# A change to a kernel

A Trainium2 kernel in raw Bass. Each change is traced through the code before it is run; then its result is given, and at the end why.

## The inputs

From the reference program:

~~~python
kernel_name = 'mk_adj_ffn_d1_adj_r2_ca9358'
_drawn_inputs = setup_inputs
def setup_inputs(seed: int=0):
    np.random.seed(seed)
    _w = jnp.asarray
    def _rec_inputs():
        import jax
        import jax.numpy as jnp
        _gk = jax.random.key(seed)
        x = -0.0002928 + 1 * jax.random.normal(jax.random.fold_in(_gk, 1), (64, 128, 128), jnp.float32)
        _w = (1.0 + jnp.arange(128, dtype=jnp.float32)) ** (-0.5)
        _w = _w / _w.mean()
        _pij = jnp.clip(0.015625 * _w[:, None] * _w[None, :], 0.0, 1.0)
        _a = jax.random.uniform(jax.random.fold_in(_gk, 2), (64, 128, 128)) < _pij
        _af = _a.astype(jnp.float32)
        adj = _af
        return (x, adj)
    x, adj = _rec_inputs()
    def _L0_gnn_setup():
        import jax, jax.numpy as jnp
        import numpy as np
        ALPHA = 0.2
        NEG = -9000000000000000.0
        key = jax.random.key(seed)
        k1, k2, k3, k4 = jax.random.split(key, 4)
        B, N, F_in, F_out = (8, 1024, 128, 128)
        x = jax.random.normal(k1, (B, N, F_in), dtype=jnp.float32)
        adj = (jax.random.uniform(k2, (B, N, N)) < 0.05).astype(jnp.float32)
        W = jax.random.normal(k3, (F_in, F_out), jnp.float32) * (1.414 * np.sqrt(2.0 / (F_in + F_out)))
        a = jax.random.normal(k4, (2 * F_out, 1), jnp.float32) * (1.414 * np.sqrt(2.0 / (2 * F_out + 1)))
        return {'input': x, 'adj': adj, 'W': W, 'a': a}
    _L0_gnn_all = _L0_gnn_setup()
    _L0_gnn_in = {k: v for k, v in _L0_gnn_all.items() if k in ('W', 'a')}
    del _L0_gnn_all
    def _L0_ffn_setup():
        import jax, jax.numpy as jnp
        import numpy as np
        TOP_K = 2
        key = jax.random.key(seed)
        ks = jax.random.split(key, 4)
        B, L, D, H, E = (8, 2048, 128, 512, 8)
        s = 0.02
        return {'x': jax.random.normal(ks[0], (B, L, D), jnp.float32), 'Wg': jax.random.normal(ks[1], (D, E), jnp.float32) * s, 'bg': jnp.zeros((E,), jnp.float32), 'W1': jax.random.normal(ks[2], (E, D, H), jnp.float32) * s, 'b1': jnp.zeros((E, H), jnp.float32), 'W2': jax.random.normal(ks[3], (E, H, D), jnp.float32) * s, 'b2': jnp.zeros((E, D), jnp.float32)}
    _L0_ffn_all = _L0_ffn_setup()
    _L0_ffn_in = {k: v for k, v in _L0_ffn_all.items() if k in ('Wg', 'bg', 'W1', 'b1', 'W2', 'b2')}
    del _L0_ffn_all
    return {'x': x, 'adj': adj, 'L0_gnn_W': _L0_gnn_in['W'], 'L0_gnn_a': _L0_gnn_in['a'], 'L0_ffn_Wg': _L0_ffn_in['Wg'], 'L0_ffn_bg': _L0_ffn_in['bg'], 'L0_ffn_W1': _L0_ffn_in['W1'], 'L0_ffn_b1': _L0_ffn_in['b1'], 'L0_ffn_W2': _L0_ffn_in['W2'], 'L0_ffn_b2': _L0_ffn_in['b2']}
def setup_inputs(seed=0):
    import zlib
    import numpy as np
    out = dict(_drawn_inputs(seed))
    spreads = {'L0_ffn_bg': (0.0, 0.1), 'L0_ffn_b1': (0.0, 0.595), 'L0_ffn_b2': (0.0, 0.1)}
    factors = {}
    for name, (base, spread) in spreads.items():
        noise = np.random.default_rng([zlib.crc32(name.encode()), seed]).standard_normal(out[name].shape)
        drawn = base * np.exp(spread * noise) if base else spread * noise
        out[name] = jnp.asarray(drawn.astype(out[name].dtype))
    for name, factor in factors.items():
        out[name] = (out[name] * factor).astype(out[name].dtype)
    return out
~~~

## The kernel

This version passes the check below. Parts that the changes do not touch are left out, as marked.

~~~python
from contextlib import ExitStack
import concourse.bass as bass
from concourse import mybir
ALU = mybir.AluOpType
ACT = mybir.ActivationFunctionType
AX = mybir.AxisListType
F32 = mybir.dt.float32
F32R = mybir.dt.float32r
BF16 = mybir.dt.bfloat16
I32 = mybir.dt.int32
P = 128
ALPHA = 0.2
NEG = -9000000000000000.0
EPS = 1e-5
LOW = -3.0e38
def gat_moe(nc, x, adj, W, a, Wg, bg, W1, b1, W2, b2, out):
    B, N, D = x.shape
    E, _, H = W1.shape
    T = B * N
    G = 4
    NB = B // G
    C = H // P
    K = 2
    SLOTS = -(-(T * K // P + E - 1) // 8) * 8
# ... lines 25 to 28 left out
    with ExitStack() as ctx:
        def sb(name, shape, dt=F32):
            return ctx.enter_context(nc.sbuf_tensor(name, shape, dt))
        def sem(name):
            return ctx.enter_context(nc.semaphore(name))
        tok_dram = nc.dram_tensor("tok_dram", (T, D), F32, kind="Internal").ap()
        y_dram = nc.dram_tensor("y_dram", (K * T + SLOTS * P, D), F32, kind="Internal").ap()
        b_dram = nc.dram_tensor("b_dram", (2, E * D), F32R, kind="Internal").ap()
        tok_store = tok_dram.rearrange("(b g n) d -> b n g d", g=G, n=N)
        y_load = y_dram[0:K * T, :].rearrange("(k b g n) d -> b k n g d", k=K, g=G, n=N)
        bank = [ctx.enter_context(nc.psum_tensor(f"bank{i}", [P, 512], F32)) for i in range(8)]
        ident = sb("ident", [P, P])
# ... lines 41 to 50 left out
        HALF = H // 2
# ... lines 52 to 61 left out
        x_ring = sb("x_ring", [P, 2, G, D])
# ... lines 63 to 67 left out
        rstd = sb("rstd", [P, 2, G])
# ... lines 69 to 71 left out
        back = sb("back", [P, 2, G])
# ... lines 73 to 75 left out
        minus1 = sb("minus1", [P, G])
        xn = sb("xn", [P, 2, G, D])
        xnT = sb("xnT", [P, G, N])
        h_sb = sb("h_sb", [P, 2, G, D + 1])
        edges = sb("edges", [P, 2, 2, G])
        alone = sb("alone", [P, 2, 2, G])
        leaky = sb("leaky", [P, 2, G])
        shift = sb("shift", [P, 2, G])
        expo = sb("expo", [P, 2, G])
        weigh = sb("weigh", [P, 5, G])
        att_a = sb("att_a", [P, G])
        att_b = sb("att_b", [P, G])
        act_h = sb("act_h", [P, 2, H])
# ... lines 89 to 96 left out
        GROUPS = K * B
# ... lines 98 to 102 left out
        QUAD = 4
# ... lines 104 to 126 left out
        HOT = 4
# ... lines 128 to 137 left out
        y_row = sb("y_row", [P, SLOTS], I32)
        gidx = [sb(f"gidx{i}", [P, 1], I32) for i in range(4)]
        yidx = [sb(f"yidx{i}", [P, 1], I32) for i in range(4)]
# ... lines 141 to 143 left out
        hT_hi = sb("hT_hi", [P, 2, H], F32R)
        hT_lo = sb("hT_lo", [P, 2, H], F32R)
        y_sb = [exp_u[:, i, :] for i in range(4)]
        AHEAD = 4
# ... lines 148 to 161 left out
        stat_step, rstd_step, normed = sem("stat_step"), sem("rstd_step"), sem("normed")
        xT_done, xT_copied = sem("xT_done"), sem("xT_copied")
        h_done, h_copied = sem("h_done"), sem("h_copied")
        mask_made, counted = sem("mask_made"), sem("counted")
        soft_step, soft_exp, att_done = sem("soft_step"), sem("soft_exp"), sem("att_done")
# ... lines 167 to 179 left out
        back_made, back2_made = sem("back_made"), sem("back2_made")
# ... lines 181 to 183 left out
        gidx_set, yidx_set = sem("gidx_set"), sem("yidx_set")
        gathered = [sem(f"gathered{i}") for i in range(4)]
        scattered = [sem(f"scattered{i}") for i in range(4)]
        gT_done, gT_high, gT_low = sem("gT_done"), sem("gT_high"), sem("gT_low")
        pre_done, gelu_done = sem("pre_done"), sem("gelu_done")
        biased = sem("biased")
        hT_done, hT_high, hT_low_done = sem("hT_done"), sem("hT_high"), sem("hT_low_done")
        y_done, y_copied = sem("y_done"), sem("y_copied")
        y_rows_in = [[sem(f"y{k}_in{i}") for i in range(AHEAD)] for k in range(K)]
        gates_made, y1_gated = sem("gates_made"), sem("y1_gated")
        first_added, both_added = sem("first_added"), sem("both_added")
        out_sent = [sem(f"out_sent{i}") for i in range(AHEAD)]
        HEAD, SOFT = 4, 11
        def attention_steps(eng, step, before_last=None):
            def at(i):
                step(i // 2, i % 2, lambda k: 0 <= i - k < NB)
            for i in range(6):
                at(i)
            with eng.Fori(3, NB // 2) as q:
                for r in range(2):
                    step(q, r, lambda k: True)
            for i in range(NB, NB + 4):
                at(i)
            if before_last:
                before_last()
            for i in range(NB + 4, NB + 6):
                at(i)
        def batch(q, r, k):
            e = (r - k) % 2
            turn = q + (r - k - e) // 2
            return turn * 2 + e, e, turn
        def slot_steps(eng, step):
            def at(i):
                step(i // 8, i % 8, lambda k: 0 <= i - k < SLOTS)
            for i in range(8):
                at(i)
            with eng.Fori(1, SLOTS // 8) as q:
                for r in range(8):
                    step(q, r, lambda k: True)
            for i in range(SLOTS, SLOTS + 7):
                at(i)
        def slot(q, r, k):
            m = (r - k) % 8
            octet = q + (r - k - m) // 8
            return octet * 8 + m, m % 4, octet * 2 + m // 4
        def hot_steps(eng, step):
            QUADS = GROUPS // QUAD
            for r in range(HOT):
                step(r, r, r == 0, False)
            with eng.Fori(1, QUADS // HOT - 1) as q:
                for r in range(HOT):
                    step(q * HOT + r, r, False, False)
            for r in range(HOT):
                step(QUADS - HOT + r, r, False, r == HOT - 1)
        def wait(eng, semaphore, value):
            if not isinstance(value, int) or value > 0:
                eng.wait_ge(semaphore, value)
        def expert_of(t, e):
            return t[bass.ds(e, 1)].rearrange("o a b -> (o a) b")
        def one(t, e):
            v = t[:, bass.ds(e, 1)]
            return v.rearrange("p o h -> p (o h)") if len(v.shape) == 3 else v.rearrange("p o c k d -> p (o c) k d")
        def flat(ap):
            return ap.rearrange("p g d -> p (g d)")
        def some(t, j):
            return t[:, bass.ds(j * G, G), :]
        def dram(t, j):
            return t[bass.ds(j, 1)].rearrange("o n g d -> (o n) g d")
# ... lines 252 to 254 left out
            def load(q, r, has):
                if has(0):
                    j, e, turn = batch(q, r, 0)
                    wait(sp, normed, j - 1)
                    sp.dma_start(x_ring[:, e], dram(x_dram, j)).then_inc(ring_in[e], 16)
                if has(5):
                    j, e, turn = batch(q, r, 5)
                    sp.wait_ge(normed2, j + 1)
                    sp.dma_start(dram(tok_store, j), xn2[:, e]).then_inc(tok_out[e], 16)
                    sp.dma_start(some(x_all, j), x2_ring[:, e]).then_inc(x2_kept[e], 16)
                if has(0):
                    j, e, turn = batch(q, r, 0)
                    wait(sp, x_in[e], turn * 16)
                    sp.dma_start(some(x_all, j), dram(x_dram, j)).then_inc(x_in[e], 16)
                    wait(sp, mask_made, j - 1)
                    sp.dma_start(adj_ring[:, e], dram(adj_dram, j)).then_inc(adj_in[e], 16)
                if has(0):
                    wait(sp, w_low, j - 1)
                    sp.dma_start(w_raw[:, e, 0, :], expert_of(W1, turn)[:, e * HALF:(e + 1) * HALF]
                                 ).then_inc(w_in[e], 16)
                    sp.dma_start(w_raw[:, e, 1, :].rearrange("p (c d) -> p c d", d=D),
                                 expert_of(W2, turn).rearrange("(c p) d -> p c d", p=P)[:, e * C // 2:(e + 1) * C // 2, :]
                                 ).then_inc(w_in[2 + e], 16)
# ... lines 278 to 290 left out
            def fetch(q, r):
                for k in range(K):
                    sp.dma_start(y_in[k][:, r], y_load[bass.ds(q * AHEAD + r, 1), k].rearrange("o n g d -> (o n) g d")
                                 ).then_inc(y_rows_in[k][r], 16)
            def send(q, r, more):
                j = q * AHEAD + r
                sp.wait_ge(both_added, j + 1)
                if more:
                    fetch(q + 1, r)
                wait(sp, out_sent[r], q * 16)
                sp.dma_start(dram(out_dram, j), some(x_all, j)).then_inc(out_sent[r], 16)
# ... lines 302 to 313 left out
        def _(pool):
# ... lines 315 to 326 left out
            def step(q, r, has):
                if has(0):
                    j, e, turn = batch(q, r, 0)
                    wait(pool, normed, j - 1)
                    pool.wait_ge(stat_step, 2 * j + 2)
                    pool.nop(nofuse=True)
                    pool.tensor_tensor(mv[:, e, :, 1], mv[:, e, :, 1], eps[:], ALU.add).then_inc(rstd_step, 1)
                    pool.wait_ge(rstd_step, 2 * j + 1)
                    pool.tensor_tensor(rstd[:, e, :], mv[:, e, :, 1], half[:], ALU.pow).then_inc(rstd_step, 1)
                if has(2):
                    j, e, turn = batch(q, r, 2)
                    pool.wait_ge(x_in[e], turn * 16 + 16)
                    wait(pool, elu_made, j)
                    pool.tensor_tensor(x_less1[:], some(x_all, j), minus1[:, 0:1].unsqueeze(2).to_broadcast([P, G, D]),
                                       ALU.add).then_inc(less1_made, 1)
                if has(3):
                    j, e, turn = batch(q, r, 3)
                    wait(pool, normed2, j - 1)
                    pool.wait_ge(stat2_step, 2 * j + 2)
                    pool.tensor_tensor(mv2[:, e, :, 1], mv2[:, e, :, 1], eps[:], ALU.add).then_inc(rstd2_step, 1)
                    pool.wait_ge(rstd2_step, 2 * j + 1)
                    pool.tensor_tensor(rstd2[:, e, :], mv2[:, e, :, 1], half[:], ALU.pow).then_inc(rstd2_step, 1)
                if has(1):
                    j, e, turn = batch(q, r, 1)
                    pool.wait_ge(w_high, j + 1)
                    w1_part = slice(e * HALF, (e + 1) * HALF)
                    w2_part = slice(e * C // 2, (e + 1) * C // 2)
                    pool.tensor_tensor(one(w1_lo, turn)[:, w1_part], w_raw[:, e, 0, :],
                                       one(w1_hi, turn)[:, w1_part].bitcast(F32), ALU.subtract)
                    pool.tensor_tensor(one(w2_hl, turn)[:, w2_part, 1, :], w_raw[:, e, 1, :].rearrange("p (c d) -> p c d", d=D),
                                       one(w2_hl, turn)[:, w2_part, 0, :].bitcast(F32), ALU.subtract).then_inc(w_low, 1)
            attention_steps(pool, step)
            pool.iota(iota_q[:], pattern=[[1, P], [0, QUAD]], base=0, channel_multiplier=0,
# ... lines 360 to 376 left out
            pool.wait_ge(b_high_made, 1)
            pool.tensor_tensor(b_low[:], b_raw[:], b_high[:].bitcast(F32), ALU.subtract).then_inc(b_low_made, 1)
            pool.wait_ge(b_low_made, 1)
            pool.dma_start(b_dram[0].rearrange("(e d) -> e d", d=D), b_high[:]).then_inc(b_parted[0], 16)
# ... lines 381 to 384 left out
            def step(q, r, has):
                if has(0):
                    j, e, turn = slot(q, r, 0)
                    pool.wait_ge(gidx_set, j + 1)
                    wait(pool, gT_done, j - 3)
                    pool.nop(nofuse=True)
                    pool.indirect_dma_start(xg[e], None, tok_dram, bass.IndirectOffsetOnAxis(ap=gidx[e][:], axis=0)
                                            ).then_inc(gathered[e], 16)
                if has(6):
                    j, e, turn = slot(q, r, 6)
                    pool.wait_ge(yidx_set, j + 1)
                    pool.wait_ge(y_copied, j + 1)
                    pool.nop(nofuse=True)
                    pool.indirect_dma_start(y_dram, bass.IndirectOffsetOnAxis(ap=yidx[e][:], axis=0), y_sb[e], None
                                            ).then_inc(scattered[e], 16)
            pool.wait_ge(tokens_stored, 1)
            slot_steps(pool, step)
# ... lines 402 to 408 left out
        def _(act):
# ... lines 410 to 414 left out
            def step(q, r, has):
                if has(2):
                    j, e, turn = batch(q, r, 2)
                    act.wait_ge(soft_step, j * SOFT + HEAD)
                    act.activation(expo[:, 0, :], shift[:, 0, :], ACT.Exp)
                    act.activation(expo[:, 1, :], shift[:, 1, :], ACT.Exp, scale=-1.0).then_inc(soft_exp, 1)
                if has(3):
                    j, e, turn = batch(q, r, 3)
                    act.wait_ge(u_done, j + 1)
                    wait(act, elu_made, j)
                    act.activation(exp_u[:].rearrange("p g d -> p (g d)"), bank[5 + e][:], ACT.Exp).then_inc(u_exp, 1)
                if has(1):
                    j, e, turn = batch(q, r, 1)
                    act.wait_ge(back_made, j + 1)
                    wait(act, xT_done, j - 1)
                    for g in range(G):
                        last = act.activation(xn[:, e, g, :], x_ring[:, e, g, :], ACT.Identity,
                                              bias=back[:, e, g:g + 1], scale=rstd[:, e, g:g + 1])
                    last.then_inc(normed, 1)
                if has(1):
                    j, e, turn = batch(q, r, 1)
                    act.wait_ge(xT_done, j + 1)
                    wait(act, h_done, j)
                    act.activation(xnT[:].rearrange("p g n -> p (g n)"), bank[0][:], ACT.Copy).then_inc(xT_copied, 1)
                if has(4):
                    j, e, turn = batch(q, r, 4)
                    act.wait_ge(back2_made, j + 1)
                    wait(act, x2T_done, j - 1)
                    wait(act, tok_out[e], turn * 16)
                    for g in range(G):
                        last = act.activation(xn2[:, e, g, :], x2_ring[:, e, g, :], ACT.Identity,
                                              bias=back2[:, e, g:g + 1], scale=rstd2[:, e, g:g + 1])
                    last.then_inc(normed2, 1)
                if has(2):
                    j, e, turn = batch(q, r, 2)
                    act.wait_ge(aT_done, j + 1)
                    wait(act, u_done, j)
                    act.activation(attT.rearrange("p g n -> p (g n)"), bank[1][:], ACT.Copy).then_inc(aT_copied, 1)
                if has(1):
                    j, e, turn = batch(q, r, 1)
                    act.wait_ge(h_done, j + 1)
                    wait(act, u_done, j - 1)
                    wait(act, soft_step, (j - 2) * SOFT + 1)
                    for b in range(2):
                        last = act.activation(h_sb[:, e, 2 * b:2 * b + 2, :], bank[3 + b][:, 0:2 * (D + 1)].rearrange(
                            "p (g d) -> p g d", g=2), ACT.Copy)
                    last.then_inc(h_copied, 1)
                if has(0):
                    j, e, turn = batch(q, r, 0)
                    act.wait_ge(w_in[e], turn * 16 + 16)
                    act.activation(one(w1_hi, turn)[:, e * HALF:(e + 1) * HALF], w_raw[:, e, 0, :], ACT.Copy)
                    act.wait_ge(w_in[2 + e], turn * 16 + 16)
                    act.activation(one(w2_hl, turn)[:, e * C // 2:(e + 1) * C // 2, 0, :],
                                   w_raw[:, e, 1, :].rearrange("p (c d) -> p c d", d=D), ACT.Copy).then_inc(w_high, 1)
                if has(4):
                    j, e, turn = batch(q, r, 4)
                    act.wait_ge(x2T_done, j + 1)
                    wait(act, logit_done, j)
                    act.activation(xn2T[:].rearrange("p g n -> p (g n)"), bank[2][:], ACT.Copy).then_inc(x2T_copied, 1)
# ... lines 474 to 476 left out
            act.wait_ge(gap_made, 1)
            act.activation(gap[:], gap[:], ACT.Exp).then_inc(gap_exp, 1)
            act.wait_ge(made_c, 1)
            def hot(n, r, first, last):
                act.wait_ge(hot_made, n + 1)
                wait(act, hot_used, n - HOT + 1)
                act.activation(hot_sv[:, r, 1].rearrange("p s g -> p (s g)"), hot_s[r].rearrange("p s g -> p (s g)"),
                               ACT.Copy, scale=node[:]).then_inc(hot_scaled, 1)
# ... lines 485 to 487 left out
            def step(q, r, has):
                if has(3):
                    j, e, turn = slot(q, r, 3)
                    act.wait_ge(gT_done, j + 1)
                    wait(act, pre_done, j - 1)
                    act.activation(xg_hi[:, e % 2], bank[e % 2][:, 0:P], ACT.Copy).then_inc(gT_high, 1)
                if has(5):
                    j, e, turn = slot(q, r, 5)
                    act.wait_ge(hT_done, j + 1)
                    wait(act, y_done, j - 1)
                    act.activation(hT_hi[:, e % 2], bank[4 + e % 2][:], ACT.Copy).then_inc(hT_high, 1)
                if has(4):
                    j, e, turn = slot(q, r, 4)
                    act.wait_ge(biased, j + 1)
                    act.activation(act_h[:, e % 2], act_h[:, e % 2], ACT.Gelu).then_inc(gelu_done, 1)
            slot_steps(act, step)
            act.wait_ge(gates_made, 1)
# ... lines 505 to 513 left out
        def _(dve):
            dve.wait_ge(const_in, 80)
            dve.tensor_tensor(a_sum[:], a_both[:, 0:1], a_both[:, 1:2], ALU.add).then_inc(a_summed, 1)
            def step(q, r, has):
                head, tail = [], []
                if has(2):
                    j2, e2, turn2 = batch(q, r, 2)
                    w = [weigh[:, k, :] for k in range(5)]
                    head = [
                        lambda: dve.tensor_copy(leaky[:, 0, :], h_sb[:, e2, :, D]),
                        lambda: dve.scalar_tensor_tensor(leaky[:, 1, :], leaky[:, 0, :], ALPHA, leaky[:, 0, :], ALU.mult, ALU.max),
                        lambda: dve.tensor_scalar(shift[:, 0, :], leaky[:, 1, :], -NEG, 0.0, ALU.add, ALU.min),
                        lambda: dve.tensor_scalar(shift[:, 1, :], leaky[:, 1, :], -NEG, 0.0, ALU.add, ALU.max),
                    ]
                    tail = [
                        lambda: dve.tensor_tensor(expo[:], expo[:], alone[:, e2], ALU.max),
                        lambda: dve.tensor_tensor(weigh[:, 0:2, :], expo[:], edges[:, e2], ALU.mult),
                        lambda: dve.tensor_tensor(w[2], w[0], w[1], ALU.add),
                        lambda: dve.reciprocal(w[3], w[2]),
# ... lines 533 to 535 left out
                    ]
                if has(0):
                    j0, e0, turn0 = batch(q, r, 0)
                    dve.wait_ge(ring_in[e0], turn0 * 16 + 16)
                    dve.nop(nofuse=True)
                for n in range(4):
                    if head:
                        dve.wait_ge(*((h_copied, j2 + 1) if n == 0 else (soft_step, j2 * SOFT + min(n, 2))))
                        head[n]().then_inc(soft_step, 1)
                    if has(0):
                        last = dve.bn_stats(stats[:, n, :], x_ring[:, e0, n, :])
                        if n == G - 1:
                            last.then_inc(stat_step, 1)
                if has(4):
                    j4, e4, turn4 = batch(q, r, 4)
                    dve.wait_ge(rstd2_step, 2 * j4 + 2)
                    dve.scalar_tensor_tensor(back2[:, e4, :], mv2[:, e4, :, 0], -1.0, rstd2[:, e4, :], ALU.mult, ALU.mult
                                             ).then_inc(back2_made, 1)
                if has(0):
                    dve.wait_ge(stat_step, 2 * j0 + 1)
                    dve.nop(nofuse=True)
                for n in range(7):
                    if tail:
                        if n == 0:
                            dve.wait_ge(soft_exp, j2 + 1)
                        elif n != 4:
                            dve.wait_ge(soft_step, j2 * SOFT + HEAD + n)
                        tail[n]().then_inc(soft_step, 1)
                    if has(0) and n < G:
                        last = dve.bn_aggr(mv[:, e0, n, :], stats[:, n, :])
                        if n == G - 1:
                            last.then_inc(stat_step, 1)
                if has(2):
                    dve.wait_ge(soft_step, j2 * SOFT + SOFT)
                    wait(dve, aT_done, j2)
                    for g in range(G):
                        last = dve.tensor_scalar(att[:, g, :], mask[:, e2, g, :], att_a[:, g:g + 1], att_b[:, g:g + 1],
# ... lines 573 to 579 left out
                if has(3):
                    j3, e3, turn3 = batch(q, r, 3)
                    dve.wait_ge(u_exp, j3 + 1)
                    dve.wait_ge(less1_made, j3 + 1)
                    dve.scalar_tensor_tensor(flat(xe[:]), flat(exp_u[:]), 1.0, flat(x_less1[:]), ALU.min, ALU.add
                                             ).then_inc(elu_made, 1)
                if has(0):
                    dve.wait_ge(adj_in[e0], turn0 * 16 + 16)
                    wait(dve, att_done, j0 - 1)
                    dve.tensor_scalar(mask[:, e0], adj_ring[:, e0], 0.0, None, ALU.is_gt).then_inc(mask_made, 1)
                if has(3):
                    dve.wait_ge(elu_made, j3 + 1)
                    wait(dve, x2_kept[e3], turn3 * 16)
                    wait(dve, normed2, j3 - 1)
                    dve.scalar_tensor_tensor(flat(x2_ring[:, e3]), bank[5 + e3][:], 0.0, flat(xe[:]), ALU.max, ALU.add
                                             ).then_inc(x2_done, 1)
                if has(0):
                    dve.wait_ge(mask_made, j0 + 1)
                    dve.tensor_reduce(edges[:, e0, 0, :], mask[:, e0], AX.X, ALU.add).then_inc(counted, 1)
                if has(3):
                    dve.wait_ge(x2_done, j3 + 1)
                    dve.nop(nofuse=True)
                    for g in range(G):
                        last = dve.bn_stats(stats2[:, g, :], x2_ring[:, e3, g, :])
                    last.then_inc(stat2_step, 1)
                if has(0):
                    dve.wait_ge(counted, j0 + 1)
                    dve.tensor_scalar(edges[:, e0, 1, :], edges[:, e0, 0, :], -1.0, float(N), ALU.mult, ALU.add)
                    dve.tensor_scalar(alone[:, e0, 0, :], edges[:, e0, 0, :], float(N), None, ALU.is_ge)
                    dve.tensor_scalar(alone[:, e0, 1, :], edges[:, e0, 0, :], 0.0, None, ALU.is_equal)
                    dve.wait_ge(rstd_step, 2 * j0 + 2)
                    dve.scalar_tensor_tensor(back[:, e0, :], mv[:, e0, :, 0], -1.0, rstd[:, e0, :], ALU.mult, ALU.mult
                                             ).then_inc(back_made, 1)
                if has(3):
                    dve.wait_ge(stat2_step, 2 * j3 + 1)
                    dve.nop(nofuse=True)
                    for g in range(G):
                        last = dve.bn_aggr(mv2[:, e3, g, :], stats2[:, g, :])
                    last.then_inc(stat2_step, 1)
            done = [0]
            def link(instruction):
                done[0] += 1
                instruction.then_inc(route, 1)
                dve.wait_ge(route, done[0])
            def top_two(start, end):
                graphs = slice(start, end)
                rev_all = rev[:].unsqueeze(1).to_broadcast([P, end - start, E])
                def over_experts(ap):
                    return ap.unsqueeze(2).to_broadcast([P, end - start, E])
# ... lines 629 to 639 left out
            def top_two_of_most():
                dve.wait_ge(rev_made, 1)
                dve.wait_ge(logit_copied, NB - 1)
                dve.wait_ge(xT_done, NB)
                top_two(0, B - G)
            attention_steps(dve, step, top_two_of_most)
            dve.wait_ge(logit_copied, NB)
            top_two(B - G, B)
            dve.tensor_tensor(gap[:], first[:, 1, :], first[:, 0, :], ALU.subtract).then_inc(gap_made, 1)
            dve.wait_ge(made_c, 1)
            link(dve.tensor_tensor(member, chosen[:, 0].rearrange("p b e -> p e b"), chosen[:, 1].rearrange("p b e -> p e b"), ALU.add))
            dve.tensor_tensor_scan(upto.rearrange("p e b -> p (e b)"), reset[:].rearrange("p e b -> p (e b)"),
                                   member.rearrange("p e b -> p (e b)"), 0.0, ALU.mult, ALU.add).then_inc(totals, 1)
            dve.wait_ge(totals, 1)
            dve.wait_ge(counts, 1)
# ... lines 655 to 669 left out
            def hot(n, r, first, last):
                def per(t, width):
                    return t[:, bass.ds(n * QUAD, QUAD)].unsqueeze(1).to_broadcast([P, width, QUAD])
                wait(dve, hot_used, n - HOT + 1)
                dve.tensor_tensor(hot_s[r], iota_s[:], per(pos_s, SLOTS), ALU.is_equal).then_inc(hot_made, 1)
                dve.tensor_tensor(hot_q[r], iota_q[:], per(pos_q, P), ALU.is_equal)
                dve.wait_ge(hot_made, n + 1)
                dve.tensor_tensor(hot_sv[:, r, 0], hot_s[r], per(code, SLOTS), ALU.mult).then_inc(hot_coded, 1)
            for e in range(2):
                dve.wait_ge(x2_kept[e], 16 * NB // 2)
# ... lines 680 to 685 left out
            link(dve.reciprocal(gate[:, 0, :], gate[:, 1, :]))
            dve.tensor_tensor(gate[:, 1, :], gap[:], gate[:, 0, :], ALU.mult).then_inc(gates_made, 1)
            link(dve.tensor_tensor(past, iota_sf[:].unsqueeze(1).to_broadcast([1, E - 1, SLOTS]),
                                   rows[0:1, 1, 0:E - 1].unsqueeze(2).to_broadcast([1, E - 1, SLOTS]), ALU.is_ge))
# ... lines 690 to 702 left out
            def step(q, r, has):
                if has(3):
                    j, e, turn = slot(q, r, 3)
                    dve.wait_ge(gT_high, j + 1)
                    dve.tensor_tensor(xg_lo[:, e % 2], bank[e % 2][:, 0:P], xg_hi[:, e % 2].bitcast(F32), ALU.subtract
                                      ).then_inc(gT_low, 1)
                if has(0):
                    j, e, turn = slot(q, r, 0)
                    wait(dve, gathered[e], turn * 16)
                    dve.tensor_copy(gidx[e][:], gather_row[:, bass.ds(j, 1)]).then_inc(gidx_set, 1)
                if has(6):
                    j, e, turn = slot(q, r, 6)
                    wait(dve, scattered[e], turn * 16)
                    dve.tensor_copy(yidx[e][:], y_row[:, bass.ds(j, 1)]).then_inc(yidx_set, 1)
                if has(4):
                    j, e, turn = slot(q, r, 4)
                    expert = dve.snap(expert_reg[e], min_val=0, max_val=E - 1)
                    dve.wait_ge(pre_done, j + 1)
                    wait(dve, hT_done, j - 1)
                    dve.tensor_tensor(act_h[:, e % 2], bank[2 + e % 2][:],
                                      b1_wide[:, bass.ds(expert, 1), :].rearrange("p o h -> p (o h)"), ALU.add
                                      ).then_inc(biased, 1)
                if r % 4 == 3 and has(3):
                    j, e, turn = slot(q, r, 3)
                    dve.load(expert_reg[0:4], slot_expert[0:1, bass.ds(j, 4)])
                if has(5):
                    j, e, turn = slot(q, r, 5)
                    dve.wait_ge(hT_high, j + 1)
                    dve.tensor_tensor(hT_lo[:, e % 2], bank[4 + e % 2][:], hT_hi[:, e % 2].bitcast(F32), ALU.subtract
                                      ).then_inc(hT_low_done, 1)
                if has(6):
                    j, e, turn = slot(q, r, 6)
                    dve.wait_ge(y_done, j + 1)
                    dve.tensor_reduce(y_sb[e], bank[6 + e % 2][:, 0:2 * D].rearrange("p (a d) -> p d a", a=2),
                                      AX.X, ALU.add).then_inc(y_copied, 1)
            slot_steps(dve, step)
            with dve.Fori(0, NB // AHEAD) as q:
                for r in range(AHEAD):
# ... lines 741 to 748 left out
        def _(pe):
            pe.wait_ge(ident_made, 1)
            pe.wait_ge(const_in, 80)
            pe.transpose(bank[0][:, 0:P], w_gat, ident[:]).then_inc(wT_done, 1)
            pe.wait_ge(wT_copied, 1)
            pe.wait_ge(a_summed, 1)
            pe.matmul(bank[1][:, 0:1], w_gatT[:], a_sum[:], start=True, stop=True).then_inc(ws_done, 1)
            pe.wait_ge(ws_copied, 1)
            def step(q, r, has):
                if has(5):
                    j, e, turn = batch(q, r, 5)
                    pe.wait_ge(x2T_copied, j + 1)
                    for g in range(G):
                        last = pe.matmul(bank[2][:, g * E:(g + 1) * E], xn2T[:, g, :], w_gate[:], start=True, stop=True)
                    last.then_inc(logit_done, 1)
                if has(1):
                    j, e, turn = batch(q, r, 1)
                    pe.wait_ge(normed, j + 1)
                    wait(pe, xT_copied, j)
                    for g in range(G):
                        last = pe.transpose(bank[0][:, g * N:(g + 1) * N], xn[:, e, g, :], ident[:])
                    last.then_inc(xT_done, 1)
                if has(2):
                    j, e, turn = batch(q, r, 2)
                    pe.wait_ge(att_done, j + 1)
                    wait(pe, aT_copied, j)
                    for g in range(G):
                        last = pe.transpose(bank[1][:, g * N:(g + 1) * N], att[:, g, :], ident[:])
                    last.then_inc(aT_done, 1)
                if has(1):
                    j, e, turn = batch(q, r, 1)
                    pe.wait_ge(xT_copied, j + 1)
                    wait(pe, h_copied, j)
                    for g in range(G):
                        last = pe.matmul(bank[3 + g // 2][:, g % 2 * (D + 1):(g % 2 + 1) * (D + 1)], xnT[:, g, :], w_gat_s[:],
                                         start=True, stop=True)
                    last.then_inc(h_done, 1)
                if has(4):
                    j, e, turn = batch(q, r, 4)
                    pe.wait_ge(normed2, j + 1)
                    wait(pe, logit_copied, j)
                    for g in range(G):
                        last = pe.transpose(bank[2][:, g * N:(g + 1) * N], xn2[:, e, g, :], ident[:])
                    last.then_inc(x2T_done, 1)
                if has(2):
                    j, e, turn = batch(q, r, 2)
                    pe.wait_ge(aT_copied, j + 1)
                    pe.wait_ge(h_copied, j + 1)
                    wait(pe, x2_done, j - 1)
                    for g in range(G):
                        last = pe.matmul(bank[5 + e][:, g * D:(g + 1) * D], attT[:, g, :], h_sb[:, e, g, 0:D], start=True, stop=True)
                    last.then_inc(u_done, 1)
            attention_steps(pe, step)
            pe.wait_ge(totals, 1)
# ... lines 803 to 805 left out
            def hot(n, r, first, last):
                pe.wait_ge(hot_coded, n + 1)
                pe.wait_ge(hot_scaled, n + 1)
                for g in range(QUAD):
                    mm = pe.matmul(bank[0][:, 0:2 * SLOTS], hot_q[r][:, :, g], hot_sv[:, r].rearrange("p a s g -> p (a s) g")[:, :, g],
                                   start=first and g == 0, stop=last and g == QUAD - 1)
                mm.then_inc(hot_used, 1)
# ... lines 813 to 817 left out
            expert_reg = [pe.alloc_register(f"expert{i}") for i in range(8)]
            def expert_at(r, k):
                return pe.snap(expert_reg[(r - k) % 8], min_val=0, max_val=E - 1)
            def step(q, r, has):
                if has(3):
                    j, e, turn = slot(q, r, 3)
                    pe.wait_ge(gathered[e], turn * 16 + 16)
                    wait(pe, gT_low, j - 1)
                    pe.transpose(bank[e % 2][:, 0:P], xg[e], ident[:]).then_inc(gT_done, 1)
                if has(4):
                    j, e, turn = slot(q, r, 4)
                    expert = expert_at(r, 4)
                    wait(pe, biased, j - 1)
                    pre = bank[2 + e % 2][:]
                    pe.wait_ge(gT_low, j + 1)
                    pe.matmul(pre, xg_hi[:, e % 2], w1_hi[:, bass.ds(expert, 1), :], start=True, stop=False)
                    pe.matmul(pre, xg_hi[:, e % 2], w1_lo[:, bass.ds(expert, 1), :], start=False, stop=False)
                    pe.matmul(pre, xg_lo[:, e % 2], w1_hi[:, bass.ds(expert, 1), :], start=False, stop=True).then_inc(pre_done, 1)
                if r % 4 == 3 and has(3):
                    j, e, turn = slot(q, r, 3)
                    pe.load(expert_reg[(r - 3) % 8:(r - 3) % 8 + 4], slot_expert[0:1, bass.ds(j, 4)])
                if has(5):
                    j, e, turn = slot(q, r, 5)
                    pe.wait_ge(gelu_done, j + 1)
                    wait(pe, hT_low_done, j - 1)
                    for c in range(C):
                        last = pe.transpose(bank[4 + e % 2][:, c * P:(c + 1) * P], act_h[:, e % 2, c * P:(c + 1) * P], ident[:])
                    last.then_inc(hT_done, 1)
                if has(6):
                    j, e, turn = slot(q, r, 6)
                    expert = expert_at(r, 6)
                    wait(pe, y_copied, j - 1)
                    y = bank[6 + e % 2]
                    pe.wait_ge(hT_low_done, j + 1)
                    for c in range(C):
                        pe.matmul(y[:, 0:2 * D], hT_hi[:, e % 2, c * P:(c + 1) * P],
                                  w2_hl[:, bass.ds(expert, 1), c, :, :], start=(c == 0), stop=False)
                        pe.matmul(y[:, 0:D], hT_lo[:, e % 2, c * P:(c + 1) * P],
                                  w2_hl[:, bass.ds(expert, 1), c, 0, :], start=False, stop=False)
                    pe.matmul(y[:, 0:D], ones_r[:], b2_hl[:, bass.ds(expert, 1), :], start=False, stop=True).then_inc(y_done, 1)
            slot_steps(pe, step)
_INS = ['x', 'adj', 'L0_gnn_W', 'L0_gnn_a', 'L0_ffn_Wg', 'L0_ffn_bg', 'L0_ffn_W1', 'L0_ffn_b1', 'L0_ffn_W2', 'L0_ffn_b2']
def kernel(**inputs):
# ... lines 861 to 866 left out
    for name in _INS:
        a = _np.ascontiguousarray(inputs[name])
        arrays[f"in_{name}_dram"] = a
        args.append(nc.dram_tensor(f"in_{name}_dram", a.shape, _mybir.dt.from_np(a.dtype), kind="ExternalInput").ap())
    shape = inputs['x'].shape
    args.append(nc.dram_tensor("out_0_dram", shape, _mybir.dt.float32, kind="ExternalOutput").ap())
# ... lines 873 to 876 left out
~~~

## The check

Each version is built for the chip and then run in the instruction-level simulator with its race detector on. The run must end, and the outputs must be finite and agree with the reference within bounds. A version can fail by a data race, a semaphore race, a deadlock, NaN or inf, wrong values, a read of memory that it has not written, or a refusal by the build. The simulator fills memory that was never written with NaN and refuses most reads of bytes that still belong to an earlier tile.

## Change 1, to the kernel above

~~~diff
--- before.py
+++ after.py
@@ -79,7 +79,7 @@
         h_sb = sb("h_sb", [P, 2, G, D + 1])
         edges = sb("edges", [P, 2, 2, G])
         alone = sb("alone", [P, 2, 2, G])
-        leaky = sb("leaky", [P, 2, G])
+        leaky = sb("leaky", [P, G])
         shift = sb("shift", [P, 2, G])
         expo = sb("expo", [P, 2, G])
         weigh = sb("weigh", [P, 5, G])
@@ -193,7 +193,7 @@
         gates_made, y1_gated = sem("gates_made"), sem("y1_gated")
         first_added, both_added = sem("first_added"), sem("both_added")
         out_sent = [sem(f"out_sent{i}") for i in range(AHEAD)]
-        HEAD, SOFT = 4, 11
+        HEAD, SOFT = 3, 10
         def attention_steps(eng, step, before_last=None):
             def at(i):
                 step(i // 2, i % 2, lambda k: 0 <= i - k < NB)
@@ -220,7 +220,7 @@
             with eng.Fori(1, SLOTS // 8) as q:
                 for r in range(8):
                     step(q, r, lambda k: True)
-            for i in range(SLOTS, SLOTS + 7):
+            for i in range(SLOTS, SLOTS + 8):
                 at(i)
         def slot(q, r, k):
             m = (r - k) % 8
@@ -390,8 +390,8 @@
                     pool.nop(nofuse=True)
                     pool.indirect_dma_start(xg[e], None, tok_dram, bass.IndirectOffsetOnAxis(ap=gidx[e][:], axis=0)
                                             ).then_inc(gathered[e], 16)
-                if has(6):
-                    j, e, turn = slot(q, r, 6)
+                if has(7):
+                    j, e, turn = slot(q, r, 7)
                     pool.wait_ge(yidx_set, j + 1)
                     pool.wait_ge(y_copied, j + 1)
                     pool.nop(nofuse=True)
@@ -418,19 +418,19 @@
                     act.wait_ge(soft_step, j * SOFT + HEAD)
                     act.activation(expo[:, 0, :], shift[:, 0, :], ACT.Exp)
                     act.activation(expo[:, 1, :], shift[:, 1, :], ACT.Exp, scale=-1.0).then_inc(soft_exp, 1)
+                if has(1):
+                    j, e, turn = batch(q, r, 1)
+                    act.wait_ge(back_made, j + 1)
+                    wait(act, xT_done, j - 1)
+                    for g in range(G):
+                        last = act.activation(xn[:, e, g, :], x_ring[:, e, g, :], ACT.Identity,
+                                              bias=back[:, e, g:g + 1], scale=rstd[:, e, g:g + 1])
+                    last.then_inc(normed, 1)
                 if has(3):
                     j, e, turn = batch(q, r, 3)
                     act.wait_ge(u_done, j + 1)
                     wait(act, elu_made, j)
                     act.activation(exp_u[:].rearrange("p g d -> p (g d)"), bank[5 + e][:], ACT.Exp).then_inc(u_exp, 1)
-                if has(1):
-                    j, e, turn = batch(q, r, 1)
-                    act.wait_ge(back_made, j + 1)
-                    wait(act, xT_done, j - 1)
-                    for g in range(G):
-                        last = act.activation(xn[:, e, g, :], x_ring[:, e, g, :], ACT.Identity,
-                                              bias=back[:, e, g:g + 1], scale=rstd[:, e, g:g + 1])
-                    last.then_inc(normed, 1)
                 if has(1):
                     j, e, turn = batch(q, r, 1)
                     act.wait_ge(xT_done, j + 1)
@@ -491,8 +491,8 @@
                     act.wait_ge(gT_done, j + 1)
                     wait(act, pre_done, j - 1)
                     act.activation(xg_hi[:, e % 2], bank[e % 2][:, 0:P], ACT.Copy).then_inc(gT_high, 1)
-                if has(5):
-                    j, e, turn = slot(q, r, 5)
+                if has(6):
+                    j, e, turn = slot(q, r, 6)
                     act.wait_ge(hT_done, j + 1)
                     wait(act, y_done, j - 1)
                     act.activation(hT_hi[:, e % 2], bank[4 + e % 2][:], ACT.Copy).then_inc(hT_high, 1)
@@ -520,10 +520,9 @@
                     j2, e2, turn2 = batch(q, r, 2)
                     w = [weigh[:, k, :] for k in range(5)]
                     head = [
-                        lambda: dve.tensor_copy(leaky[:, 0, :], h_sb[:, e2, :, D]),
-                        lambda: dve.scalar_tensor_tensor(leaky[:, 1, :], leaky[:, 0, :], ALPHA, leaky[:, 0, :], ALU.mult, ALU.max),
-                        lambda: dve.tensor_scalar(shift[:, 0, :], leaky[:, 1, :], -NEG, 0.0, ALU.add, ALU.min),
-                        lambda: dve.tensor_scalar(shift[:, 1, :], leaky[:, 1, :], -NEG, 0.0, ALU.add, ALU.max),
+                        lambda: dve.scalar_tensor_tensor(leaky[:], h_sb[:, e2, :, D], ALPHA, h_sb[:, e2, :, D], ALU.mult, ALU.max),
+                        lambda: dve.tensor_scalar(shift[:, 0, :], leaky[:], -NEG, 0.0, ALU.add, ALU.min),
+                        lambda: dve.tensor_scalar(shift[:, 1, :], leaky[:], -NEG, 0.0, ALU.add, ALU.max),
                     ]
                     tail = [
                         lambda: dve.tensor_tensor(expo[:], expo[:], alone[:, e2], ALU.max),
@@ -539,13 +538,13 @@
                     dve.wait_ge(ring_in[e0], turn0 * 16 + 16)
                     dve.nop(nofuse=True)
                 for n in range(4):
-                    if head:
-                        dve.wait_ge(*((h_copied, j2 + 1) if n == 0 else (soft_step, j2 * SOFT + min(n, 2))))
-                        head[n]().then_inc(soft_step, 1)
                     if has(0):
                         last = dve.bn_stats(stats[:, n, :], x_ring[:, e0, n, :])
                         if n == G - 1:
                             last.then_inc(stat_step, 1)
+                    if n < len(head):
+                        dve.wait_ge(*((h_copied, j2 + 1) if n == 0 else (soft_step, j2 * SOFT + 1)))
+                        head[n]().then_inc(soft_step, 1)
                 if has(4):
                     j4, e4, turn4 = batch(q, r, 4)
                     dve.wait_ge(rstd2_step, 2 * j4 + 2)
@@ -603,10 +602,8 @@
                         last = dve.bn_stats(stats2[:, g, :], x2_ring[:, e3, g, :])
                     last.then_inc(stat2_step, 1)
                 if has(0):
-                    dve.wait_ge(counted, j0 + 1)
-                    dve.tensor_scalar(edges[:, e0, 1, :], edges[:, e0, 0, :], -1.0, float(N), ALU.mult, ALU.add)
-                    dve.tensor_scalar(alone[:, e0, 0, :], edges[:, e0, 0, :], float(N), None, ALU.is_ge)
-                    dve.tensor_scalar(alone[:, e0, 1, :], edges[:, e0, 0, :], 0.0, None, ALU.is_equal)
+                    dve.wait_ge(counted, 2 * j0 + 1)
+                    dve.tensor_scalar(edges[:, e0, 1, :], edges[:, e0, 0, :], -1.0, float(N), ALU.mult, ALU.add).then_inc(counted, 1)
                     dve.wait_ge(rstd_step, 2 * j0 + 2)
                     dve.scalar_tensor_tensor(back[:, e0, :], mv[:, e0, :, 0], -1.0, rstd[:, e0, :], ALU.mult, ALU.mult
                                              ).then_inc(back_made, 1)
@@ -616,6 +613,9 @@
                     for g in range(G):
                         last = dve.bn_aggr(mv2[:, e3, g, :], stats2[:, g, :])
                     last.then_inc(stat2_step, 1)
+                if has(0):
+                    dve.wait_ge(counted, 2 * j0 + 2)
+                    dve.tensor_scalar(alone[:, e0], edges[:, e0, ::-1, :], 0.0, None, ALU.is_equal)
             done = [0]
             def link(instruction):
                 done[0] += 1
@@ -710,10 +710,15 @@
                     j, e, turn = slot(q, r, 0)
                     wait(dve, gathered[e], turn * 16)
                     dve.tensor_copy(gidx[e][:], gather_row[:, bass.ds(j, 1)]).then_inc(gidx_set, 1)
+                if has(7):
+                    j, e, turn = slot(q, r, 7)
+                    wait(dve, scattered[e], turn * 16)
+                    dve.tensor_copy(yidx[e][:], y_row[:, bass.ds(j, 1)]).then_inc(yidx_set, 1)
                 if has(6):
                     j, e, turn = slot(q, r, 6)
-                    wait(dve, scattered[e], turn * 16)
-                    dve.tensor_copy(yidx[e][:], y_row[:, bass.ds(j, 1)]).then_inc(yidx_set, 1)
+                    dve.wait_ge(hT_high, j + 1)
+                    dve.tensor_tensor(hT_lo[:, e % 2], bank[4 + e % 2][:], hT_hi[:, e % 2].bitcast(F32), ALU.subtract
+                                      ).then_inc(hT_low_done, 1)
                 if has(4):
                     j, e, turn = slot(q, r, 4)
                     expert = dve.snap(expert_reg[e], min_val=0, max_val=E - 1)
@@ -725,13 +730,8 @@
                 if r % 4 == 3 and has(3):
                     j, e, turn = slot(q, r, 3)
                     dve.load(expert_reg[0:4], slot_expert[0:1, bass.ds(j, 4)])
-                if has(5):
-                    j, e, turn = slot(q, r, 5)
-                    dve.wait_ge(hT_high, j + 1)
-                    dve.tensor_tensor(hT_lo[:, e % 2], bank[4 + e % 2][:], hT_hi[:, e % 2].bitcast(F32), ALU.subtract
-                                      ).then_inc(hT_low_done, 1)
-                if has(6):
-                    j, e, turn = slot(q, r, 6)
+                if has(7):
+                    j, e, turn = slot(q, r, 7)
                     dve.wait_ge(y_done, j + 1)
                     dve.tensor_reduce(y_sb[e], bank[6 + e % 2][:, 0:2 * D].rearrange("p (a d) -> p d a", a=2),
                                       AX.X, ALU.add).then_inc(y_copied, 1)
@@ -824,6 +824,13 @@
                     pe.wait_ge(gathered[e], turn * 16 + 16)
                     wait(pe, gT_low, j - 1)
                     pe.transpose(bank[e % 2][:, 0:P], xg[e], ident[:]).then_inc(gT_done, 1)
+                if has(6):
+                    j, e, turn = slot(q, r, 6)
+                    pe.wait_ge(gelu_done, j + 1)
+                    wait(pe, hT_low_done, j - 1)
+                    for c in range(C):
+                        last = pe.transpose(bank[4 + e % 2][:, c * P:(c + 1) * P], act_h[:, e % 2, c * P:(c + 1) * P], ident[:])
+                    last.then_inc(hT_done, 1)
                 if has(4):
                     j, e, turn = slot(q, r, 4)
                     expert = expert_at(r, 4)
@@ -836,16 +843,9 @@
                 if r % 4 == 3 and has(3):
                     j, e, turn = slot(q, r, 3)
                     pe.load(expert_reg[(r - 3) % 8:(r - 3) % 8 + 4], slot_expert[0:1, bass.ds(j, 4)])
-                if has(5):
-                    j, e, turn = slot(q, r, 5)
-                    pe.wait_ge(gelu_done, j + 1)
-                    wait(pe, hT_low_done, j - 1)
-                    for c in range(C):
-                        last = pe.transpose(bank[4 + e % 2][:, c * P:(c + 1) * P], act_h[:, e % 2, c * P:(c + 1) * P], ident[:])
-                    last.then_inc(hT_done, 1)
-                if has(6):
-                    j, e, turn = slot(q, r, 6)
-                    expert = expert_at(r, 6)
+                if has(7):
+                    j, e, turn = slot(q, r, 7)
+                    expert = expert_at(r, 7)
                     wait(pe, y_copied, j - 1)
                     y = bank[6 + e % 2]
                     pe.wait_ge(hT_low_done, j + 1)
~~~

### Trace

1. Hunks in diff order:
 - `leaky` shrinks from `[P, 2, G]` to `[P, G]`.
 - `HEAD, SOFT` goes from 4, 11 to 3, 10.
 - The `slot_steps` epilogue runs to SLOTS + 8.
 - Pool scatter moves from lag 6 to 7 (`yidx`, `y_sb`, `scattered`).
 - ACT `xn` activation moves ahead of the `exp_u` activation.
 - ACT `hT_hi` moves from lag 5 to 6 (banks 4, 5).
 - The DVE head drops from four operations to three; `bn_stats` now precedes each head operation.
 - `counted` rises twice per batch; `alone` becomes one operation on `edges[:, e0, ::-1, :]` at the end of the step.
 - DVE `yidx` and `y_copied` move to lag 7, `hT_lo` to lag 6 and earlier in the step.
 - PE hT transposes move to lag 6, before `pre`; `y` moves to lag 7 with `expert_at(r, 7)`.

2. Sizes: B=64, G=4, so NB=16. T=8192, T*K/P=128, plus 7 is 135, so SLOTS=136, divisible by 8. SBUF shrinks.

3. New head. Operation 0 writes `leaky[:]` from `h_sb[:, e2, :, D]`, `[P, G]` in and out, immediate ALPHA: max(0.2h, h), as before. It waits `h_copied` j2+1. Operations 1 and 2 wait `soft_step` at j2*SOFT+1 and read `leaky`. All operands are SBUF and start at partition 0, so no quadrant question arises. Rewriting `leaky` for the next batch comes after `dve.wait_ge(soft_step, j2 * SOFT + SOFT)`, which covers both readers.

4. Counts of `soft_step`. Head gives 3, the tail's seven give 10 = SOFT. For batch 0: ACT waits 3; tail n=1 waits 4, n=2 waits 5, n=3 waits 6, n=5 waits 8, n=6 waits 9, final wait 10. Batch 5: base 50, ACT at 53, end at 60. Batch 15: 150, 153, 160. Tail entries for n=4 to 6 are left out, but they are unchanged and `elif n != 4` is too. Does ACT overwrite `h_sb` too early? `wait(act, soft_step, (j - 2) * SOFT + 1)` requires head operation 0 of batch j-2, now the sole DVE reader of column D among the printed lines.

5. `bn_stats` before head. It follows the `ring_in` wait and its nop. Could it overwrite `stats` while the previous `bn_aggr` reads? In the previous step the `counted` wait depends on a DVE instruction issued after `bn_aggr`; the Trainium skill's PSUM page calls the VectorE queue strict FIFO. That earlier read is finished. With `has(0)` false, `n < len(head)` still emits three heads; with head empty it emits none.

6. `counted`. Batch 0: reduce gives 1, wait 1, `edges[...,1,:]` gives 2, wait 2. Batch 7: 15 and 16. Batch 15: 31 and 32. Both waits are on DVE, after their own increments. No other printed line waits on it.

7. `alone` values. Reversed, row 0 is `edges[1]` = N - count, row 1 is count. Row 0 tests N - count == 0, equal to the old count >= N since count never exceeds 128; row 1 tests count == 0 as before. Shapes are `[P, 2, G]` on both sides, inside the tensor: offset G, step -G, count 2. Is a negative step legal? Access patterns are step and count pairs, and the Trainium skill's SBUF page records VectorE reads with a step backwards, so hardware takes it. Whether the builder's slicing accepts `::-1` is not shown; this remains as residual risk.

8. Ordering of `alone`. It carries no increment. Batch j writes it at the end of step j; tail n=0 reads it in step j+2. In step j+1 DVE waits on `stat_step` or `soft_step` values raised by later DVE instructions. For j=0, step 1 waits `stat_step` 3. For j=15, step 16 has head for batch 14 and waits `soft_step` 141. The write is complete before the read. The earlier reader of the same half, batch j-2's tail in step j, finished at its `SOFT` wait.

9. ACT reorder at attention step i. `xn` for i-1 waits `back_made` i, raised at the end of DVE step i-1, and `xT_done` i-2, from PE step i-2. DVE step i-1 needs `u_exp` of batch i-4, given in ACT step i-1. No cycle. Did any consumer use `normed` as proof that `exp_u` was done? DVE waits `u_exp` itself before reading `exp_u`, and PE reuses bank 5+e only after `x2_done` j-1, which follows that read. `xn` half reuse is closed by `xT_done` j-1.

10. Slot loop edges. Slot 0 reaches lag 7 at i=7, in the prologue. Loop trips start at i=8, where i-7>=1. The last slot 135 reaches lag 7 at i=142; the epilogue covers 136..143, and i=143 has 143-7=136, not below SLOTS. All four engines share this helper; each `scattered` semaphore still gets 34 increments of 16.

11. Experts on PE. At r=3 registers 0..3 load for the current octet; at r=7, 4..7. Lag 7 at r=2 uses register 3 of the old octet, one step before reload. At r=3, after the load, it uses register 4, untouched. At r=6 it uses 7, reloaded at r=7; at r=7 it uses 0, loaded at r=3. At i=142, r=6 uses 7, loaded at i=135 for slot 135. Eight registers just suffice. DVE uses only lag 4, before its load, so its four registers suffice.

12. Two halves of `act_h`. At step i DVE writes slot i-4 over slot i-6. Is the transpose of i-6 complete? `wait(dve, hT_done, j - 1)` with j=i-4 demands i-5, hence slots 0..i-6. For i=20: slot 16 over slot 14, wait 15. PE performs that transpose in step 20 before `pre(16)`, and it needs `gelu_done` 15, from ACT step 18. ACT's in-place Gelu for slot 14 is ordered before the transpose by the same wait.

13. hT banks and buffers. Transposing slot 14 into bank 4 waits `hT_low_done` 13, so slot 12's reads are finished; DVE's read of it followed `hT_high`. ACT writes `hT_hi` slot 14 after `y_done` 13, so slot 12's matmuls are finished. DVE writes `hT_lo` after `hT_high` 15, inheriting that. PE `y(13)` waits `hT_low_done` 14, which implies `hT_hi` too.

14. Output side. `y(13)` into bank 7 waits `y_copied` 12, so slot 11's read is finished. DVE's `yidx` wait on `scattered[1]` with slot 13, turn 3, is 48: slots 1, 5, 9 landed, before both `yidx[1]` and `y_sb[1]` are rewritten. Only one scatter uses that semaphore at a time. Pool waits both `yidx_set` and `y_copied` at j+1.

15. Cycle check at i=20. PE: gT(17), hT(14), pre(16), y(13). ACT: gT_high(17) needs `pre_done` 16 from PE 19; hT_hi(14) needs `y_done` 13 from PE 19; gelu(16) needs biased. DVE: gT_low(17), gidx(20), yidx(13), hT_lo(14), biased(16), reduce(13). PE's pre(16) needs gT_low(16), DVE step 19; y(13) needs hT_lo(13), DVE step 19. DVE 19 ends at reduce(12), needing y(12) of PE step 19. Every edge points to an earlier step or position. Pool gather(20) needs gT_done 17, PE step 19, and its scatter needs reduce(13), which waits for no later gather.

16. Weighing. No buffer, bank, register or count is left uncovered. The riskiest new access is DVE overwriting `act_h` two slots on, closed by `wait(dve, hT_done, j - 1)`; the second is lag 7's register 3 use one step before reload, closed by program order. The reversed slice is the only open builder question. The forecast is a pass.

Verdict before the run: it passes the check (chance of passing: 86 in 100).

### Result

The version passed the check.

## Why change 1 passed

A near version failed with a data race:

~~~text
RaceCondition: Single-core race (core 0)
READ(edges) without proper synchronization with prior op WRITE(edges) which is DVE instruction #12, but this READ is only synchronized with DVE instructions through #11.
Prior Instruction I-1754 : DVE TensorScalarPtr wait:S[counted]>=1 out=[dt.float32@edges_set+4:[[16, 128], [1, 4]]] in=[dt.float32@edges_set:[[16, 128], [1, 4]], -1, 128] op0=AluOpType.mult reverse0=False op1=AluOpType.add reverse1=False apply_transpose=False is_tensor_scalar_addr=False is_scalar_tensor_tensor=False is_tensor_tensor_scan=False negate_second_output=False 
[cut]
~~~

From that version to this one (the hunks that bear on the fault; 10 others are left out):

~~~diff
--- before.py
+++ after.py
@@ -603,7 +603,6 @@
                     last.then_inc(stat2_step, 1)
                 if has(0):
-                    dve.wait_ge(counted, j0 + 1)
-                    dve.tensor_scalar(edges[:, e0, 1, :], edges[:, e0, 0, :], -1.0, float(N), ALU.mult, ALU.add)
-                    dve.tensor_scalar(alone[:, e0], edges[:, e0, ::-1, :], 0.0, None, ALU.is_equal)
+                    dve.wait_ge(counted, 2 * j0 + 1)
+                    dve.tensor_scalar(edges[:, e0, 1, :], edges[:, e0, 0, :], -1.0, float(N), ALU.mult, ALU.add).then_inc(counted, 1)
                     dve.wait_ge(rstd_step, 2 * j0 + 2)
                     dve.scalar_tensor_tensor(back[:, e0, :], mv[:, e0, :, 0], -1.0, rstd[:, e0, :], ALU.mult, ALU.mult
@@ -615,4 +614,7 @@
                         last = dve.bn_aggr(mv2[:, e3, g, :], stats2[:, g, :])
                     last.then_inc(stat2_step, 1)
+                if has(0):
+                    dve.wait_ge(counted, 2 * j0 + 2)
+                    dve.tensor_scalar(alone[:, e0], edges[:, e0, ::-1, :], 0.0, None, ALU.is_equal)
             done = [0]
             def link(instruction):
~~~

The easiest place to break is the merged `alone` operation. The old kernel's two `alone` operations read only `edges[:, e0, 0, :]`, protected by `dve.wait_ge(counted, j0 + 1)` after the reduce. The new one reads `edges[:, e0, ::-1, :]`, including row 1, which DVE has just written.

The near version issued the `tensor_scalar` writing row 1 and then `alone`, with no increment or wait between. Its message names that writer: I-1754, `wait:S[counted]>=1`, multiply by -1, add 128, DVE instruction #12. The READ was synchronized only through #11. The reader is cut from the message, but the printed lines fix it. In batch 0 the reduce is DVE instruction #11 and this writer #12, and the only other printed reader of row 1, in the tail two steps later, comes after waits on later DVE increments. The reader is `alone`, the next printed instruction.

Here the writer carries `.then_inc(counted, 1)`, and `alone` follows `dve.wait_ge(counted, 2 * j0 + 2)`. Each batch adds two, so batch 0 waits 1 and 2, batch 15 waits 31 and 32. The increments can only come from the reduce and this writer.

The deciding rule is in the message: queue order does not synchronize a DVE read with a DVE write. The Trainium skill's VectorE page agrees that a same-engine read-after-write is not made safe by the DRAIN. The simulator pass settles nothing about the chip; not run there.

The trace in hindsight. The forecast was right. Step 6 decided it: `counted` reaches 2 in batch 0 and "wait 2" precedes `alone`. It recounted values only and did not say that this wait orders the row 1 write before its read; step 8 covered the write of `alone`, not the read of `edges`. Step 16 ranked `act_h` as riskiest and left `edges` unnamed. Step 4 rested on left-out tail entries, and steps 4 and 6 limit their claims to printed lines. The doubt in steps 7 and 16 over the builder taking `::-1` is settled: the near version, which already had it, built and ran.

To carry over. When merged DVE operations make one instruction read bytes that the preceding DVE instruction wrote, check that a wait that covers the write, or an explicit drain, stands before the reader, and where an increment is added for it, recount every wait on that semaphore.
